# A change to a kernel

A Trainium2 kernel in raw Bass for eight cores. Each change is traced through the code before it is run; then its result is given, and at the end why.

## The inputs

From the reference program:

~~~python
kernel_name = 'mk_seq_postln_d1_jaxref_r8_8a362b'
~~~

The reference program's inputs, by name, type and shape, before any split over the cores:

~~~text
L0_attn_x: float32 [16, 512, 128]
L0_attn_Wq: float32 [128, 128]
L0_attn_bq: float32 [128]
L0_attn_Wk: float32 [128, 128]
L0_attn_bk: float32 [128]
L0_attn_Wv: float32 [128, 128]
L0_attn_bv: float32 [128]
L0_attn_Wo: float32 [128, 128]
L0_attn_bo: float32 [128]
L0_attn_Wks: float32 [128]
L0_attn_bks: float32 []
L0_ffn_gate_w: float32 [8, 128]
L0_ffn_w1: float32 [8, 128, 128]
L0_ffn_w2: float32 [8, 128, 128]
L0_ffn_w3: float32 [8, 128, 128]
L0_ffn_w1s: float32 [1, 128, 128]
L0_ffn_w2s: float32 [1, 128, 128]
L0_ffn_w3s: float32 [1, 128, 128]
~~~

## The kernel

This version passes the check below. Parts that the changes do not touch are left out, as marked.

~~~python
from contextlib import ExitStack
import numpy as np
import concourse.bass as bass
from concourse import mybir
ALU = mybir.AluOpType
ACT = mybir.ActivationFunctionType
F32 = mybir.dt.float32
BF16 = mybir.dt.bfloat16
F32R = mybir.dt.float32r
AX_X = mybir.AxisListType.X
CORES = 8
P = 128
BATCH, T, C = 16, 512, 128
SEQS = BATCH // CORES
HEADS = 16
HS = C // HEADS
KEEP = 64
QB = 64
NBLK = T // QB
NCAND = NBLK - 1
TURNS = SEQS * NBLK
EXPERTS = 8
NE = EXPERTS + 1
HIDDEN = 128
TILES = T // P
UNITS = 2
UT = SEQS * TILES // UNITS
UTOK = UT * P
SCALE = 1.0 / HS ** 0.5
EPS = 1e-5
MASKED = -1e30
KVS = 2 * C + 1
HALVES = 2
SLOTS = HEADS // HALVES
PAIRS = SLOTS // 2
GRP = 4
VW = C + 2 * HS
VRING = 3
KRING = 3
SHARED = EXPERTS
ORDER = [SHARED] + list(range(EXPERTS))
N_UP = UNITS * NE
BIG = -MASKED
CONST_PARTS = [("ident", P), ("before", P), ("seen", P), ("future", P), ("future0", P), ("minus_same", P),
# ... lines 45 to 64 left out
def post_ln_layer(nc, x, x_t, wq_t, bq, w_kvs, b_kvs, wo_t, bo, gate_t, w1, w3, w2, consts, out):
    gate_dram = nc.dram_tensor("gate_dram", (UNITS, EXPERTS, UTOK), F32, kind="Internal").ap()
    with ExitStack() as ctx:
        def sb(name, shape, dt=F32):
            return ctx.enter_context(nc.sbuf_tensor(name, shape, dt))
        def bank(name):
            return ctx.enter_context(nc.psum_tensor(name, [P, 512], F32))
        def sem(name):
            return ctx.enter_context(nc.semaphore(name))
# ... lines 74 to 97 left out
        wo2 = sb("wo2", [P, 2, C])
# ... lines 99 to 104 left out
        xn_sb = sb("xn_sb", [P, SEQS, TILES, C])
# ... lines 106 to 122 left out
        probs = sb("probs", [P, 2, HEADS, QB])
        rden = sb("rden", [P, 2, QB])
        attn = sb("attn", [P, SEQS, 2, 2, QB])
        z1 = sb("z1", [P, UNITS, UT, C])
        stats = sb("stats", [P, 2, UT, 6])
        mv = sb("mv", [P, 2, UT, 2])
        var = sb("var", [P, 2, UT])
        rstd = sb("rstd", [P, 2, UT])
        eps = sb("eps", [P, UT])
        warm = sb("warm", [P, UT])
        minus_half = sb("minus_half", [P, UT])
        x1 = sb("x1", [P, UNITS, UT, C])
# ... lines 135 to 146 left out
        gate_b = [sb("gate_b", [P, EXPERTS, UTOK]),
                  qbd_bf[:].rearrange("p s k j q -> p (s k j q)").bitcast(F32).rearrange("p (e t) -> p e t", e=EXPERTS)]
# ... lines 149 to 152 left out
        xe = sb("xe", [P, 2, UTOK])
        halves_of_x = q_hl[:].rearrange("p s k v q -> p s (k v q)").rearrange("p s (w t) -> p s w t", w=2)
        x_hi, x_lo = halves_of_x[:, :, 0, :], halves_of_x[:, :, 1, :]
        tanh_g = probs[:, 0].rearrange("p h q -> p (h q)").rearrange("p (b t) -> p b t", t=UTOK)
        hid = probs[:, 1].rearrange("p h q -> p (h q)").rearrange("p (b t) -> p b t", t=UTOK)
        z2 = z1
        y_sb = xn_sb[:].rearrange("p s t c -> p (s t) c").rearrange("p (u j) c -> p u j c", j=UT)
# ... lines 160 to 162 left out
        bank_o = bank("bank_o")
        bank_m = bank("bank_m")
# ... lines 165 to 167 left out
        xt_in = [sem(f"xt_in{s}") for s in range(SEQS)]
        xn_in = sem("xn_in")
        gate_out = sem("gate_out")
        gate_in = [sem("gate_in0"), sem("gate_in1")]
        y_out = sem("y_out")
        q_done, kv_done, tp_done, count_done = sem("q_done"), sem("kv_done"), sem("tp_done"), sem("count_done")
        a_done, b_done, o_done, y_done = sem("a_done"), sem("b_done"), sem("o_done"), sem("y_done")
# ... lines 175 to 179 left out
        bq_in, qbd_zeroed, wq_ready, wkvs_ready = sem("bq_in"), sem("qbd_zeroed"), sem("wq_ready"), sem("wkvs_ready")
        bias_ready, bias_new_zeroed, bias_new_ready = sem("bias_ready"), sem("bias_new_zeroed"), sem("bias_new_ready")
        x1t_ready, lexp_ready, gate_rows_ready = sem("x1t_ready"), sem("lexp_ready"), sem("gate_rows_ready")
        tanh_done, x_hi_ready, w_hi_ready = sem("tanh_done"), sem("x_hi_ready"), sem("w_hi_ready")
        wo2_ready = sem("wo2_ready")
        tables_ready, ones_zeroed = sem("tables_ready"), sem("ones_zeroed")
        qbf_ready, qhi_ready, q_lo_done = sem("qbf_ready"), sem("qhi_ready"), sem("q_lo_done")
        kvs_ready, ties_done, beats_ready = sem("kvs_ready"), sem("ties_done"), sem("beats_ready")
        perm_ready, mask_ready, max_ready = sem("perm_ready"), sem("mask_ready"), sem("max_ready")
        rden_done, attn_ready, z1_ready = sem("rden_done"), sem("attn_ready"), sem("z1_ready")
        stats_done, mv_ready, x1_ready = sem("stats_done"), sem("mv_ready"), sem("x1_ready")
        gate_step, lsub_ready, gate_ready = sem("gate_step"), sem("lsub_ready"), sem("gate_ready")
        gated_done, hid_ready, x_lo_ready = sem("gated_done"), sem("hid_ready"), [sem("x_lo_ready0"), sem("x_lo_ready1")]
        z2_ready, stats2_done, mv2_ready, y_ready = sem("z2_ready"), sem("stats2_done"), sem("mv2_ready"), sem("y_ready")
        half_set, vals_zeroed = sem("half_set"), sem("vals_zeroed")
        kt_lo_ready, kt_hi_ready, vals_ready = sem("kt_lo_ready"), sem("kt_hi_ready"), sem("vals_ready")
        weighted, res_ready, w_lo_ready = sem("weighted"), sem("res_ready"), sem("w_lo_ready")
        var_done, rstd_ready = sem("var_done"), sem("rstd_ready")
        var2_done, rstd2_ready, xe_ready = sem("var2_done"), sem("rstd2_ready"), sem("xe_ready")
        N_WQ, N_WEIGHTS = 2, 5
        GATES_FIRST = 2
        HALF_ROWS = [slice(P // HALVES * g, P // HALVES * (g + 1)) for g in range(HALVES)]
        FIRST = 2
        SPREAD = 16 * SLOTS
        ZEROING = 3
        W_PIECE = NE // 3
        W_PIECES = [(w, slice(e, e + W_PIECE)) for w in range(2) for e in range(0, NE, W_PIECE)]
        W_HI_AT, W_LO_AT = 7, 8
        BY_POOL = (6,)
        def wait(eng, s, count):
            if count > 0:
                eng.wait_ge(s, count)
        def turn_of(i):
            return i % SEQS, i // SEQS
        def cand_of(k):
            return max(k, 1)
        def nth(s, c):
            return SEQS * (c - 1) + s + 1
        def by_head_dim(ap):
            return ap.rearrange("p (g s d) -> p g d s", g=HALVES, s=SLOTS)
        def in_rows(ap):
            return ap.rearrange("p (g d s) -> p g d s", g=HALVES, s=SLOTS)
        def slot_rows(h):
            return slice(h, P, SLOTS)
        def nth_tile(s, t):
            return SEQS * t + s + 1
        def place(s, t):
            half = TILES // UNITS
            return t // half, half * s + t % half
        def mask_of(s, k):
            return mask0[:] if k == 0 else mask[:, s, k - 1, :]
        def banks_of(n):
            return bank_a if n % 2 == 0 else bank_b
        def x_of(n):
            return x1t[:, n // NE, :] if n % NE == 0 else xe[:, n % 2, :]
        block = ctx.enter_context(nc.Block())
        @block.sync
        def _(sp):
            sp.dma_start(xt_sb[:, 0, :], x_t[0]).then_inc(xt_in[0], 16)
            sp.dma_start(wkvs_in_sb[:], w_kvs).then_inc(wkvs_in, 16)
            sp.dma_start(table[:], consts).then_inc(table_in, 16)
            sp.dma_start(xt_sb[:, 1, :], x_t[1]).then_inc(xt_in[1], 16)
            for s in range(SEQS):
                sp.dma_start(xn_sb[:, s], x[s].rearrange("(t p) c -> p t c", p=P)).then_inc(xn_in, 16)
            sp.wait_ge(qbd_zeroed, ZEROING)
            for s in range(SEQS):
                sp.wait_ge(q_ready, s + 1)
                for h in range(SLOTS):
                    sp.dma_start(qbd_bf[slot_rows(h), s, FIRST:NBLK, h, :],
                                 q_bf[slot_rows(h), s, FIRST * QB:T].rearrange("p (k q) -> p k q", q=QB)
                                 ).then_inc(spread_bf_in[s], 16)
                sp.wait_ge(q_lo_done, s + 1)
                for h in range(SLOTS):
                    sp.dma_start(qbd_hl[slot_rows(h), s, FIRST:NBLK, :, h, :].rearrange("p k v q -> p (k v) q").bitcast(F32),
                                 q_hl[slot_rows(h), s, FIRST:NBLK].rearrange("p k v q -> p (k v) q").bitcast(F32)
                                 ).then_inc(spread_hl_in[s], 16)
            for dst, src in [(wo_in, wo_t), (gate_w[:], gate_t), (w_in[:, 0], w1), (w_in[:, 1], w3), (w2_sb[:], w2)]:
                sp.dma_start(dst, src).then_inc(weights_in, 16)
            for u in range(UNITS):
                sp.wait_ge(gate_rows_ready, u + 1)
                sp.dma_start(gate_dram[u], gate_rows[:]).then_inc(gate_out, 16)
                sp.wait_ge(gate_out, 16 * u + 16)
                if u == 0:
                    sp.wait_ge(w_lo_ready, len(W_PIECES))
                    sp.wait_ge(wo2_ready, 1)
                else:
                    sp.wait_ge(a_done, HALVES * TURNS)
                for part, e in enumerate((slice(0, GATES_FIRST), slice(GATES_FIRST, EXPERTS))):
                    sp.dma_start(gate_b[u][:, e, :].rearrange("p e t -> p (e t)"),
                                 gate_dram[u, e].rearrange("e t -> (e t)").partition_broadcast(P)
                                 ).then_inc(gate_in[part], 16)
            half = TILES // UNITS
            for u in range(UNITS):
                sp.wait_ge(y_ready, u + 1)
                for s in range(SEQS):
                    sp.dma_start(out[s].rearrange("(t p) c -> p t c", p=P)[:, half * u:half * (u + 1), :],
                                 y_sb[:, u, half * s:half * (s + 1), :]).then_inc(y_out, 16)
            sp.wait_ge(y_out, 16 * UNITS * SEQS)
        @block.gpsimd
        def _(pool):
# ... lines 280 to 287 left out
            def spread_lo(s):
                shape = [P, FIRST, SLOTS, QB]
                pool.tensor_tensor(
                    qbd_hl[:, s, 0:FIRST, 1], q_hl[:, s, 0:FIRST, 1].unsqueeze(2).to_broadcast(shape),
                    tables["head"].unsqueeze(1).unsqueeze(3).to_broadcast(shape), ALU.mult).then_inc(qlo_ready, 1)
            def chosen(s, c):
                pool.wait_ge(beats_ready, nth(s, c))
                wait(pool, kv_done, nth(s, c) - 1 if c > 1 else s)
                pool.tensor_scalar(perm[:], tables["slot"], wins[:], None, ALU.is_equal).then_inc(perm_ready, 1)
# ... lines 297 to 312 left out
            def weigh(i):
                pool.wait_ge(exp_done, HALVES * i + 2)
                e = probs[0:QB, i % 2]
                pool.tensor_tensor(e, e, tables["times"][0:QB, :].unsqueeze(1).to_broadcast([QB, HEADS, QB]),
                                   ALU.mult).then_inc(weighted, 1)
            def inverse_deviation(u, sets, moments_ready, added, ready):
                pool.wait_ge(moments_ready, u + 1)
                pool.tensor_tensor(var[:, sets], mv[:, sets, :, 1], eps[:], ALU.add).then_inc(added, 1)
                pool.wait_ge(added, u + 1)
                pool.tensor_tensor(rstd[:, sets], var[:, sets], minus_half[:], ALU.pow).then_inc(ready, 1)
            def scale_x(n):
                u, e = n // NE, n % NE
                if e == 0:
                    return
                if e in (1, 1 + GATES_FIRST):
                    pool.wait_ge(gate_in[0 if e == 1 else 1], 16 * u + 16)
                wait(pool, x_lo_ready[n % 2], n // 2)
                pool.tensor_tensor(x_of(n), x1t[:, u, :], gate_b[u][:, ORDER[e], :], ALU.mult).then_inc(xe_ready, 1)
            def lower_x(n):
                pool.wait_ge(x_hi_ready, n + 1)
                pool.tensor_tensor(x_lo[:, n % 2, :], x_of(n), x_hi[:, n % 2, :], ALU.subtract).then_inc(x_lo_ready[n % 2], 1)
            pool.wait_ge(table_in, 16)
            def begin(s):
                pool.wait_ge(q_lo_done, s + 1)
                spread_lo(s)
                spread_values(s, 1)
            begin(0)
            for i in range(TURNS + 2):
# ... lines 341 to 351 left out
                if i in (3, 4):
                    pool.wait_ge(bo_in, 16)
                    pool.wait_ge(xn_in, 16 * SEQS)
                    pool.tensor_tensor(xn_sb[:, i - 3], xn_sb[:, i - 3], bo_sb[:].unsqueeze(1).to_broadcast([P, TILES, C]),
                                       ALU.add).then_inc(res_ready, 1)
                if 0 <= i - W_LO_AT < len(W_PIECES):
                    w, of = W_PIECES[i - W_LO_AT]
                    pool.wait_ge(w_hi_ready, i - W_LO_AT + 1)
                    pool.tensor_tensor(w_lo[:, w, of, :], w_in[:, w, of, :], w_hi[:, w, of, :], ALU.subtract).then_inc(w_lo_ready, 1)
                if i == 11:
                    inverse_deviation(0, 0, mv_ready, var_done, rstd_ready)
            for n in range(N_UP):
                if n == 4:
                    inverse_deviation(1, 0, mv_ready, var_done, rstd_ready)
                if n == NE + 4:
                    inverse_deviation(0, 1, mv2_ready, var2_done, rstd2_ready)
                scale_x(n)
                if n - 1 in BY_POOL:
                    lower_x(n - 1)
            inverse_deviation(1, 1, mv2_ready, var2_done, rstd2_ready)
        @block.tensor
        def _(pe):
            def mm(out_, lhs, rhs, start=True, stop=True):
                return pe.matmul(out_, lhs, rhs, start=start, stop=stop, skip_group_check=True)
            m_read = [q_lo_done, 0]
            def use_bank_m(reader, count_after):
                wait(pe, *m_read)
                m_read[:] = reader, count_after
            def turn_bq():
                pe.wait_ge(bq_row_ready, 2)
                mm(bank_o[:, 0:1], bq_row[:], ones_row[:]).then_inc(bq_done, 1)
            def queries(s):
                pe.wait_ge(xt_in[s], 16)
                use_bank_m(q_lo_done, s + 1)
                mm(bank_m[:], wq_sb[:], xt_sb[:, s, :]).then_inc(q_done, 1)
            def project(s, c):
                if c == 1:
                    pe.wait_ge(xt_in[s], 16)
                    mm(bank_kv[s][:, 0:KVS], xt_sb[:, s, 0:P], wkvs_sb[:]).then_inc(kv_done, 1)
                    return
                pe.wait_ge(mask_ready, nth(s, c - 1))
                mm(bank_kv[s][KEEP:P, 0:KVS], xt_sb[:, s, QB * c:QB * (c + 1)], wkvs_sb[:])
                pe.wait_ge(perm_ready, nth(s, c - 1))
                mm(bank_kv[s][0:KEEP, 0:KVS], perm[:], kvs[:, s, (c - 1) % 2, :]).then_inc(kv_done, 1)
            def turn(s, c):
                pe.wait_ge(kvs_ready, nth(s, c))
                pe.transpose(bank_kv[s][:, 3 * P:4 * P], kvs[:, s, c % 2, 2 * C:KVS].to_broadcast([P, P]), ident)
                use_bank_m(kt_lo_ready, nth(s, c))
                pe.transpose(bank_m[:, 0:P], kvs[:, s, c % 2, 0:C], ident).then_inc(tp_done, 1)
            def count(s, c):
                pe.wait_ge(beats_ready, nth(s, c))
                mm(bank_kv[s][:, 3 * P:4 * P], seen_bf[:], beats[:], stop=False)
                mm(bank_kv[s][:, 3 * P:4 * P], ident_bf[:], future_bf[:], start=False).then_inc(count_done, 1)
# ... lines 405 to 450 left out
            def values(i):
                s, k = turn_of(i)
                c = cand_of(k)
                wait(pe, attn_ready, i)
                pe.wait_ge(vals_ready, nth(s, c))
                pe.wait_ge(exp_done, HALVES * i + 2)
                if k == 0:
                    pe.wait_ge(weighted, s + 1)
                for col in range(2):
                    for r in range(2):
                        for g in range(GRP):
                            rows = slice(32 * g, 32 * g + 32)
                            lhs = ones_pair[:, r, :] if col else vals[:, s, c % VRING, C * r + 32 * g:C * r + 32 * g + 32]
                            h = 4 * g + 2 * r
                            last = mm(bank_o[rows, P * col:P * (col + 1)], lhs,
                                      probs[:, i % 2, h:h + 2, :].rearrange("p h q -> p (h q)"),
                                      start=col == 0 and r == 0, stop=r == 1)
                last.then_inc(o_done, 1)
            def project_out(s, t):
                n = nth_tile(s, t)
                pe.wait_ge(attn_ready, SEQS * (2 * t + 1) + s + 1)
                if n == 1:
                    pe.wait_ge(wo2_ready, 1)
                use_bank_m(z1_ready, n)
                for h in range(2):
                    last = mm(bank_m[:, 0:C], attn[:, s, h].rearrange("p k q -> p (k q)"), wo2[:, h, :],
                              start=h == 0, stop=h == 1)
                last.then_inc(y_done, 1)
            def turn_x1(u):
                pe.wait_ge(x1_ready, u + 1)
                use_bank_m(x1t_ready, u + 1)
                for t in range(UT):
                    last = pe.transpose(bank_m[:, t * P:(t + 1) * P], x1[:, u, t, :], ident)
                last.then_inc(x1t_done, 1)
            def gate_logits(u):
                use_bank_m(lsub_ready, u + 1)
                for t in range(UT):
                    last = mm(bank_m[:, EXPERTS * t:EXPERTS * (t + 1)], x1t[:, u, t * P:(t + 1) * P], gate_w[:])
                last.then_inc(logit_done, 1)
            def turn_gates(u):
                pe.wait_ge(gate_ready, u + 1)
                use_bank_m(gate_rows_ready, u + 1)
                for t in range(UT):
                    last = pe.transpose(bank_m[0:EXPERTS, t * P:(t + 1) * P], gate[:, t, :], ident)
                last.then_inc(gatet_done, 1)
            def up(n):
                e = ORDER[n % NE]
                if n == 0:
                    pe.wait_ge(max_ready, HALVES * TURNS)
                    pe.wait_ge(w_lo_ready, len(W_PIECES))
                elif n == 1:
                    pe.wait_ge(exp_done, HALVES * TURNS)
                else:
                    pe.wait_ge(hid_ready, n - 1)
                pe.wait_ge(x_lo_ready[n % 2], n // 2 + 1)
                hi, lo = x_hi[:, n % 2, :], x_lo[:, n % 2, :]
                for w, (bank_, done) in enumerate(zip(banks_of(n), (g_done, u_done))):
                    mm(bank_[:], w_hi[:, w, e, :], hi, stop=False)
                    mm(bank_[:], w_hi[:, w, e, :], lo, start=False, stop=False)
                    mm(bank_[:], w_lo[:, w, e, :], hi, start=False).then_inc(done, 1)
            def down(n):
                u, e = n // NE, n % NE
                pe.wait_ge(hid_ready, n + 1)
                if e == 0:
                    pe.wait_ge(mask_ready, nth(SEQS - 1, NCAND))
                    pe.wait_ge(kt_lo_ready, nth(SEQS - 1, NCAND))
                for t in range(UT):
                    last = mm(bank_kv[u][:, t * C:(t + 1) * C], hid[:, n % 2, t * P:(t + 1) * P], w2_sb[:, ORDER[e], :],
                              start=e == 0 and t == 0, stop=e == NE - 1)
                if e == NE - 1:
                    last.then_inc(ffn_done, 1)
# ... lines 522 to 530 left out
            for i in range(TURNS + 2):
# ... lines 532 to 548 left out
                    turn(1, 1)
                if i < TURNS and k + 2 <= NCAND:
                    project(s, k + 2)
                if i >= TURNS:
                    up(i - TURNS)
                if i == 12:
                    turn_x1(0)
                if i == 13:
                    gate_logits(0)
                if i >= 2:
                    values(i - 2)
            project_out(0, TILES - 1)
            for n in range(N_UP):
                if 2 <= n + 1 < N_UP:
                    up(n + 1)
                if n == 0:
                    project_out(1, TILES - 1)
                down(n)
                if n == 2:
                    turn_x1(1)
                if n == 3:
                    gate_logits(1)
                if n == 5:
                    turn_gates(1)
        @block.scalar
        def _(act):
# ... lines 575 to 587 left out
            def queries(s):
                act.wait_ge(q_done, s + 1)
                act.activation(q_bf[:, s], bank_m[:], ACT.Identity, bias=bq_sb[:])
                act.activation(q_hl[:, s, :, 0, :], bank_m[:].rearrange("p (k q) -> p k q", q=QB), ACT.Identity,
                               bias=bq_sb[:]).then_inc(q_ready, 1)
            def keys(s, c):
                act.wait_ge(tp_done, nth(s, c))
                if c > KRING:
                    act.wait_ge(b_done, HALVES * (SEQS * (c - KRING) + s + 1))
                act.activation(kt_hi[:, s, c % KRING, :], bank_m[:, 0:P], ACT.Copy).then_inc(kt_hi_ready, 1)
                act.activation(kt_bf[:, s, c % KRING, :], bank_m[:, 0:P], ACT.Copy).then_inc(kt_ready, 1)
            def masks(s, c):
                act.wait_ge(count_done, nth(s, c))
                act.activation(mask[:, s, c - 1, :], bank_kv[s][:, 3 * P:4 * P], ACT.Relu, bias=too_many[:],
                               scale=BIG).then_inc(mask_ready, 1)
            def exps(i, g):
                act.wait_ge(b_done, HALVES * i + g + 1)
                act.activation(probs[:, i % 2, SLOTS * g:SLOTS * (g + 1)].rearrange("p h q -> p (h q)"),
                               bank_b[g][:], ACT.Exp, scale=SCALE).then_inc(exp_done, 1)
            def copy_x1t(u):
                act.wait_ge(x1t_done, u + 1)
                act.wait_ge(kv_done, nth(SEQS - 1, NCAND))
                act.activation(x1t[:, u], bank_m[:], ACT.Copy).then_inc(x1t_ready, 1)
            def exp_gates(u):
                act.wait_ge(lsub_ready, u + 1)
                act.activation(lexp[:], lsub[:], ACT.Exp).then_inc(lexp_ready, 1)
            def copy_gates(u):
                act.wait_ge(gatet_done, u + 1)
                wait(act, gate_out, 16 * u)
                act.activation(gate_rows[:], bank_m[0:EXPERTS, :], ACT.Copy).then_inc(gate_rows_ready, 1)
            def upper_x(n):
                if n < 2:
                    act.wait_ge(qhi_ready, SEQS)
                    act.wait_ge(qlo_ready, SEQS)
                    act.wait_ge(spread_hl_in[n], SPREAD)
                    act.wait_ge(b_done, HALVES * SEQS * FIRST)
                wait(act, u_done, n - 1)
                if n % NE:
                    act.wait_ge(xe_ready, n - n // NE)
                else:
                    act.wait_ge(x1t_ready, n // NE + 1)
                act.activation(x_hi[:, n % 2, :], x_of(n), ACT.Copy).then_inc(x_hi_ready, 1)
            def tanh(n):
                act.wait_ge(g_done, n + 1)
                if n < 2:
                    act.wait_ge(o_done, TURNS - 1)
                wait(act, hid_ready, n - 1)
                act.activation(tanh_g[:, n % 2], banks_of(n)[0][:], ACT.Tanh, scale=0.5).then_inc(tanh_done, 1)
            queries(0)
            keys(0, 1)
            queries(1)
            for i in range(TURNS + 1):
# ... lines 640 to 650 left out
                if i == 13:
                    exp_gates(0)
                if i == 12:
                    copy_x1t(0)
                if 0 <= i - W_HI_AT < len(W_PIECES):
                    w, of = W_PIECES[i - W_HI_AT]
                    act.wait_ge(weights_in, 16 * N_WEIGHTS)
                    act.activation(w_hi[:, w, of, :], w_in[:, w, of, :], ACT.Copy).then_inc(w_hi_ready, 1)
                if i == 13:
                    upper_x(0)
                if i == 15:
                    upper_x(1)
            for n in range(N_UP):
                if n < 2:
                    upper_x(n + 2)
                tanh(n)
                if 2 <= n < N_UP - 2:
                    upper_x(n + 2)
                if n == 3:
                    copy_x1t(1)
                if n == 4:
                    exp_gates(1)
                if n == 5:
                    copy_gates(1)
        @block.vector
        def _(dve):
# ... lines 677 to 695 left out
            def spread(from_, to, done):
                shape = [P, FIRST, SLOTS, QB]
                dve.tensor_tensor(to, from_.unsqueeze(2).to_broadcast(shape),
                                  tables["head"].unsqueeze(1).unsqueeze(3).to_broadcast(shape), ALU.mult).then_inc(done, 1)
            def spread_bf(s):
                spread(q_bf[:, s, 0:FIRST * QB].rearrange("p (k q) -> p k q", q=QB), qbd_bf[:, s, 0:FIRST], qbf_ready)
            def spread_hi(s):
                spread(q_hl[:, s, 0:FIRST, 0], qbd_hl[:, s, 0:FIRST, 0], qhi_ready)
            def split_q(s):
                dve.wait_ge(q_ready, s + 1)
                dve.scalar_tensor_tensor(q_hl[:, s, :, 1, :], bank_m[:].rearrange("p (k q) -> p k q", q=QB), bq_sb[:],
                                         q_hl[:, s, :, 0, :], ALU.add, ALU.subtract).then_inc(q_lo_done, 1)
            def split_keys(s, c):
                dve.wait_ge(kt_hi_ready, nth(s, c))
                dve.wait_ge(kt_ready, nth(s, c))
                dve.tensor_tensor(kt_lo[:, s, c % KRING, :], bank_m[:, 0:P], kt_hi[:, s, c % KRING, :],
                                  ALU.subtract).then_inc(kt_lo_ready, 1)
            def candidates(s, c):
                dve.wait_ge(kv_done, nth(s, c))
                if c > 2:
                    dve.wait_ge(vals_ready, nth(s, c - 2))
                bias = bias_all if c == 1 else bias_new
                if c == 2 and s == 0:
                    dve.wait_ge(bias_new_ready, 1)
                dve.tensor_tensor(kvs[:, s, c % 2, :], bank_kv[s][:, 0:KVS], bias[:], ALU.add).then_inc(kvs_ready, 1)
            def ranks(s, c):
                dve.wait_ge(tp_done, nth(s, c))
                own = kvs[:, s, c % 2, 2 * C:KVS]
                others = bank_kv[s][:, 3 * P:4 * P]
                dve.scalar_tensor_tensor(ties[:], others, own, tables["before"], ALU.is_equal, ALU.mult).then_inc(ties_done, 1)
                dve.wait_ge(ties_done, nth(s, c))
                wait(dve, count_done, nth(s, c) - 1)
                wait(dve, perm_ready, min(nth(s, c) - 1, SEQS * (NCAND - 1)))
                dve.scalar_tensor_tensor(beats[:], others, own, ties[:], ALU.is_lt, ALU.add,
                                         accum_out=wins[:]).then_inc(beats_ready, 1)
            def maxima(i):
                wait(dve, maxmask_ready, HALVES * (i - 1))
                for g in range(HALVES):
                    dve.wait_ge(a_done, HALVES * i + g + 1)
                    dve.tensor_reduce(rowmax[:, i % 2, g], bank_a[g][:].rearrange("p (a j) -> p a j", a=PAIRS),
                                      AX_X, ALU.max).then_inc(max_ready, 1)
            def normalise(i):
                s, k = turn_of(i)
                dve.wait_ge(o_done, i + 1)
                dve.reciprocal(rden[:].rearrange("p h q -> p (h q)"), bank_o[:, P:2 * P]).then_inc(rden_done, 1)
                dve.wait_ge(rden_done, i + 1)
                if k >= 2 and k % 2 == 0:
                    dve.wait_ge(y_done, nth_tile(s, k // 2 - 1))
                dve.tensor_tensor(attn[:, s, :, k % 2, :], bank_o[:, 0:P].rearrange("p (h q) -> p h q", h=2), rden[:],
                                  ALU.mult).then_inc(attn_ready, 1)
            def residual(s, t):
                u, j = place(s, t)
                n = nth_tile(s, t)
                dve.wait_ge(y_done, n)
                if t == 0:
                    dve.wait_ge(res_ready, s + 1)
                dve.tensor_tensor(z1[:, u, j, :], bank_m[:, 0:C], xn_sb[:, s, t, :], ALU.add).then_inc(z1_ready, 1)
            def moments(u, sets, z, summed, ready):
                for t in range(UT):
                    dve.bn_stats(stats[:, sets, t, :], z[:, t, :]).then_inc(summed, 1)
                dve.wait_ge(summed, UT * (u + 1))
                for t in range(UT):
                    last = dve.bn_aggr(mv[:, sets, t, :], stats[:, sets, t, :])
                last.then_inc(ready, 1)
            def norm1_moments(u):
                dve.wait_ge(z1_ready, UT * (u + 1))
                moments(u, 0, z1[:, u], stats_done, mv_ready)
            def norm1(u):
                dve.wait_ge(rstd_ready, u + 1)
                for t in range(UT):
                    last = dve.tensor_scalar(x1[:, u, t, :], z1[:, u, t, :], mv[:, 0, t, 0:1], rstd[:, 0, t:t + 1],
                                             ALU.subtract, ALU.mult)
                last.then_inc(x1_ready, 1)
            def norm2_moments(u):
                dve.wait_ge(ffn_done, u + 1)
                dve.tensor_tensor(z2[:, u], bank_kv[u][:].rearrange("p (t c) -> p t c", c=C), x1[:, u], ALU.add).then_inc(z2_ready, 1)
                dve.wait_ge(z2_ready, u + 1)
                moments(u, 1, z2[:, u], stats2_done, mv2_ready)
            def norm2(u):
                dve.wait_ge(rstd2_ready, u + 1)
                for t in range(UT):
                    last = dve.tensor_scalar(y_sb[:, u, t, :], z2[:, u, t, :], mv[:, 1, t, 0:1], rstd[:, 1, t:t + 1],
                                             ALU.subtract, ALU.mult)
                last.then_inc(y_ready, 1)
            over_e = [P, UT, EXPERTS]
            over_ee = [P, UT, EXPERTS, EXPERTS]
            GATE_STEPS = 9
            def gates_shift(u):
                logits = bank_m[:, 0:UT * EXPERTS].rearrange("p (t e) -> p t e", e=EXPERTS)
                dve.wait_ge(logit_done, u + 1)
                dve.tensor_reduce(lmax[:], logits, AX_X, ALU.max).then_inc(gate_step, 1)
                dve.wait_ge(gate_step, GATE_STEPS * u + 1)
                dve.tensor_tensor(lsub[:], logits, lmax[:].unsqueeze(2).to_broadcast(over_e),
                                  ALU.subtract).then_inc(lsub_ready, 1)
            def gate_chain(u, ins, at_):
                ins.then_inc(gate_step, 1)
                dve.wait_ge(gate_step, GATE_STEPS * u + at_)
            def pairs_of_scores():
                return score[:].unsqueeze(2).to_broadcast(over_ee), score[:].unsqueeze(3).to_broadcast(over_ee)
            def gates_softmax(u):
                dve.wait_ge(lexp_ready, u + 1)
                gate_chain(u, dve.tensor_reduce(lsum[:], lexp[:], AX_X, ALU.add), 2)
                gate_chain(u, dve.reciprocal(linv[:], lsum[:]), 3)
                gate_chain(u, dve.tensor_tensor(score[:], lexp[:], linv[:].unsqueeze(2).to_broadcast(over_e), ALU.mult), 4)
                other, own = pairs_of_scores()
                gate_chain(u, dve.tensor_tensor(equal[:], other, own, ALU.is_equal), 5)
                ee = equal[:].rearrange("p t e f -> p t (e f)")
                gate_chain(u, dve.tensor_tensor(ee, ee, tables["lower8"].unsqueeze(1).to_broadcast(
                    [P, UT, EXPERTS ** 2]), ALU.mult), 6)
            def gates_choose(u):
                other, own = pairs_of_scores()
                gate_chain(u, dve.tensor_tensor(better[:], other, own, ALU.is_gt), 7)
                gate_chain(u, dve.tensor_tensor(better[:], better[:], equal[:], ALU.add), 8)
                gate_chain(u, dve.tensor_reduce(rank8[:], better[:], AX_X, ALU.add), 9)
                dve.scalar_tensor_tensor(gate[:], rank8[:], 1.5, score[:], ALU.is_lt, ALU.mult).then_inc(gate_ready, 1)
            def lower_x(n):
                dve.wait_ge(x_hi_ready, n + 1)
                dve.tensor_tensor(x_lo[:, n % 2, :], x_of(n), x_hi[:, n % 2, :], ALU.subtract).then_inc(x_lo_ready[n % 2], 1)
            def hidden(n):
                dve.wait_ge(tanh_done, n + 1)
                gated = tanh_g[:, n % 2]
                bank_of_g, bank_of_u = banks_of(n)
                dve.scalar_tensor_tensor(gated, gated, 1.0, bank_of_g[:], ALU.add, ALU.mult).then_inc(gated_done, 1)
                dve.wait_ge(u_done, n + 1)
                dve.wait_ge(gated_done, n + 1)
                dve.scalar_tensor_tensor(hid[:, n % 2, :], gated, 0.5, bank_of_u[:], ALU.mult, ALU.mult).then_inc(hid_ready, 1)
            dve.wait_ge(bias_in, 32)
            dve.tensor_copy(in_rows(bias_all[:, 0:C]), by_head_dim(bias_k_in[:])).then_inc(bias_ready, 1)
            dve.wait_ge(bias_ready, 1)
# ... lines 825 to 832 left out
            for i in range(TURNS + 2):
                s, k = turn_of(i)
                if i < TURNS and k < NCAND:
                    ranks(s, k + 1)
                if 1 <= i and turn_of(i - 1)[1] + 2 <= NCAND:
                    split_keys(turn_of(i - 1)[0], turn_of(i - 1)[1] + 2)
                if i > TURNS:
                    lower_x(2)
                if i >= 3:
                    normalise(i - 3)
                if i < TURNS:
                    maxima(i)
                if i == 12:
                    norm1(0)
                if i == 13:
                    gates_shift(0)
                if i == 0:
# ... lines 850 to 854 left out
                    candidates(s, k + 2)
                if i >= 4 and turn_of(i - 4)[1] % 2 == 1:
                    residual(turn_of(i - 4)[0], turn_of(i - 4)[1] // 2)
                if i == 5:
                    dve.wait_ge(weights_in, 16 * N_WEIGHTS)
                    for h in range(2):
                        last = dve.tensor_scalar(wo2[:, h, :], wo_in, tables["odd"][:, h:h + 1], None, ALU.mult)
                    last.then_inc(wo2_ready, 1)
                if i == 11:
                    norm1_moments(0)
                if i == 13:
                    gates_softmax(0)
                    gates_choose(0)
                if i == 14:
                    lower_x(0)
                if i == 16:
                    lower_x(1)
            lower_x(3)
            normalise(TURNS - 1)
            residual(0, TILES - 1)
            for n in range(N_UP):
                hidden(n)
                if n == 0:
                    residual(1, TILES - 1)
                if 2 <= n < N_UP - 2 and n + 2 not in BY_POOL:
                    lower_x(n + 2)
                if n == 0:
                    norm1_moments(1)
                if n == 1:
                    norm1(1)
                if n == 3:
                    gates_shift(1)
                if n == 4:
# ... lines 888 to 895 left out
def kernel(**inputs):
# ... lines 897 to 920 left out
    args = [nc.dram_tensor(n, v.shape, mybir.dt.from_np(v.dtype), kind="ExternalInput").ap() for n, v in maps[0].items()]
    args.append(nc.dram_tensor("out_y", (SEQS, T, C), F32, kind="ExternalOutput").ap())
# ... lines 923 to 926 left out
~~~

## The check

Each version is built for the chip and then run in the instruction-level simulator with its race detector on. The run must end, and the outputs must be finite and agree with the reference within bounds. A version can fail by a data race, a semaphore race, a deadlock, NaN or inf, wrong values, a read of memory that it has not written, or a refusal by the build. The simulator fills memory that was never written with NaN and refuses most reads of bytes that still belong to an earlier tile.

## Change 1, to the kernel above

~~~diff
--- before.py
+++ after.py
@@ -128,6 +128,7 @@
         mv = sb("mv", [P, 2, UT, 2])
         var = sb("var", [P, 2, UT])
         rstd = sb("rstd", [P, 2, UT])
+        shift = sb("shift", [P, UT])
         eps = sb("eps", [P, UT])
         warm = sb("warm", [P, UT])
         minus_half = sb("minus_half", [P, UT])
@@ -153,7 +154,7 @@
         xe = sb("xe", [P, 2, UTOK])
         halves_of_x = q_hl[:].rearrange("p s k v q -> p s (k v q)").rearrange("p s (w t) -> p s w t", w=2)
         x_hi, x_lo = halves_of_x[:, :, 0, :], halves_of_x[:, :, 1, :]
-        tanh_g = probs[:, 0].rearrange("p h q -> p (h q)").rearrange("p (b t) -> p b t", t=UTOK)
+        silu_g = probs[:, 0].rearrange("p h q -> p (h q)").rearrange("p (b t) -> p b t", t=UTOK)
         hid = probs[:, 1].rearrange("p h q -> p (h q)").rearrange("p (b t) -> p b t", t=UTOK)
         z2 = z1
         y_sb = xn_sb[:].rearrange("p s t c -> p (s t) c").rearrange("p (u j) c -> p u j c", j=UT)
@@ -168,7 +169,7 @@
         xt_in = [sem(f"xt_in{s}") for s in range(SEQS)]
         xn_in = sem("xn_in")
         gate_out = sem("gate_out")
-        gate_in = [sem("gate_in0"), sem("gate_in1")]
+        gate_in = [[sem(f"gate_in{u}_{e}") for e in range(EXPERTS)] for u in range(UNITS)]
         y_out = sem("y_out")
         q_done, kv_done, tp_done, count_done = sem("q_done"), sem("kv_done"), sem("tp_done"), sem("count_done")
         a_done, b_done, o_done, y_done = sem("a_done"), sem("b_done"), sem("o_done"), sem("y_done")
@@ -180,16 +181,16 @@
         bq_in, qbd_zeroed, wq_ready, wkvs_ready = sem("bq_in"), sem("qbd_zeroed"), sem("wq_ready"), sem("wkvs_ready")
         bias_ready, bias_new_zeroed, bias_new_ready = sem("bias_ready"), sem("bias_new_zeroed"), sem("bias_new_ready")
         x1t_ready, lexp_ready, gate_rows_ready = sem("x1t_ready"), sem("lexp_ready"), sem("gate_rows_ready")
-        tanh_done, x_hi_ready, w_hi_ready = sem("tanh_done"), sem("x_hi_ready"), sem("w_hi_ready")
+        silu_done, x_hi_ready, w_hi_ready = sem("silu_done"), sem("x_hi_ready"), sem("w_hi_ready")
         wo2_ready = sem("wo2_ready")
         tables_ready, ones_zeroed = sem("tables_ready"), sem("ones_zeroed")
         qbf_ready, qhi_ready, q_lo_done = sem("qbf_ready"), sem("qhi_ready"), sem("q_lo_done")
         kvs_ready, ties_done, beats_ready = sem("kvs_ready"), sem("ties_done"), sem("beats_ready")
         perm_ready, mask_ready, max_ready = sem("perm_ready"), sem("mask_ready"), sem("max_ready")
         rden_done, attn_ready, z1_ready = sem("rden_done"), sem("attn_ready"), sem("z1_ready")
-        stats_done, mv_ready, x1_ready = sem("stats_done"), sem("mv_ready"), sem("x1_ready")
+        stats_done, mv_ready, x1_ready, shift_ready = sem("stats_done"), sem("mv_ready"), sem("x1_ready"), sem("shift_ready")
         gate_step, lsub_ready, gate_ready = sem("gate_step"), sem("lsub_ready"), sem("gate_ready")
-        gated_done, hid_ready, x_lo_ready = sem("gated_done"), sem("hid_ready"), [sem("x_lo_ready0"), sem("x_lo_ready1")]
+        hid_ready, x_lo_ready = sem("hid_ready"), [sem("x_lo_ready0"), sem("x_lo_ready1")]
         z2_ready, stats2_done, mv2_ready, y_ready = sem("z2_ready"), sem("stats2_done"), sem("mv2_ready"), sem("y_ready")
         half_set, vals_zeroed = sem("half_set"), sem("vals_zeroed")
         kt_lo_ready, kt_hi_ready, vals_ready = sem("kt_lo_ready"), sem("kt_hi_ready"), sem("vals_ready")
@@ -197,7 +198,6 @@
         var_done, rstd_ready = sem("var_done"), sem("rstd_ready")
         var2_done, rstd2_ready, xe_ready = sem("var2_done"), sem("rstd2_ready"), sem("xe_ready")
         N_WQ, N_WEIGHTS = 2, 5
-        GATES_FIRST = 2
         HALF_ROWS = [slice(P // HALVES * g, P // HALVES * (g + 1)) for g in range(HALVES)]
         FIRST = 2
         SPREAD = 16 * SLOTS
@@ -226,6 +226,8 @@
         def place(s, t):
             half = TILES // UNITS
             return t // half, half * s + t % half
+        def y_bank(s, t):
+            return bank_o if (s, t) == (SEQS - 1, TILES - 1) else bank_m
         def mask_of(s, k):
             return mask0[:] if k == 0 else mask[:, s, k - 1, :]
         def banks_of(n):
@@ -264,10 +266,8 @@
                     sp.wait_ge(wo2_ready, 1)
                 else:
                     sp.wait_ge(a_done, HALVES * TURNS)
-                for part, e in enumerate((slice(0, GATES_FIRST), slice(GATES_FIRST, EXPERTS))):
-                    sp.dma_start(gate_b[u][:, e, :].rearrange("p e t -> p (e t)"),
-                                 gate_dram[u, e].rearrange("e t -> (e t)").partition_broadcast(P)
-                                 ).then_inc(gate_in[part], 16)
+                for e in range(EXPERTS):
+                    sp.dma_start(gate_b[u][:, e, :], gate_dram[u, e].partition_broadcast(P)).then_inc(gate_in[u][e], 16)
             half = TILES // UNITS
             for u in range(UNITS):
                 sp.wait_ge(y_ready, u + 1)
@@ -315,8 +315,10 @@
                 e = probs[0:QB, i % 2]
                 pool.tensor_tensor(e, e, tables["times"][0:QB, :].unsqueeze(1).to_broadcast([QB, HEADS, QB]),
                                    ALU.mult).then_inc(weighted, 1)
-            def inverse_deviation(u, sets, moments_ready, added, ready):
-                pool.wait_ge(moments_ready, u + 1)
+            def inverse_deviation(u, sets, moments_ready, per_unit, added, ready):
+                pool.wait_ge(moments_ready, per_unit * (u + 1))
+                if sets == 0:
+                    wait(pool, x1_ready, u)
                 pool.tensor_tensor(var[:, sets], mv[:, sets, :, 1], eps[:], ALU.add).then_inc(added, 1)
                 pool.wait_ge(added, u + 1)
                 pool.tensor_tensor(rstd[:, sets], var[:, sets], minus_half[:], ALU.pow).then_inc(ready, 1)
@@ -324,8 +326,7 @@
                 u, e = n // NE, n % NE
                 if e == 0:
                     return
-                if e in (1, 1 + GATES_FIRST):
-                    pool.wait_ge(gate_in[0 if e == 1 else 1], 16 * u + 16)
+                pool.wait_ge(gate_in[u][ORDER[e]], 16)
                 wait(pool, x_lo_ready[n % 2], n // 2)
                 pool.tensor_tensor(x_of(n), x1t[:, u, :], gate_b[u][:, ORDER[e], :], ALU.mult).then_inc(xe_ready, 1)
             def lower_x(n):
@@ -359,16 +360,16 @@
                     pool.wait_ge(w_hi_ready, i - W_LO_AT + 1)
                     pool.tensor_tensor(w_lo[:, w, of, :], w_in[:, w, of, :], w_hi[:, w, of, :], ALU.subtract).then_inc(w_lo_ready, 1)
                 if i == 11:
-                    inverse_deviation(0, 0, mv_ready, var_done, rstd_ready)
+                    inverse_deviation(0, 0, mv_ready, UT, var_done, rstd_ready)
             for n in range(N_UP):
-                if n == 4:
-                    inverse_deviation(1, 0, mv_ready, var_done, rstd_ready)
+                if n == 3:
+                    inverse_deviation(1, 0, mv_ready, UT, var_done, rstd_ready)
                 if n == NE + 4:
-                    inverse_deviation(0, 1, mv2_ready, var2_done, rstd2_ready)
+                    inverse_deviation(0, 1, mv2_ready, 1, var2_done, rstd2_ready)
                 scale_x(n)
                 if n - 1 in BY_POOL:
                     lower_x(n - 1)
-            inverse_deviation(1, 1, mv2_ready, var2_done, rstd2_ready)
+            inverse_deviation(1, 1, mv2_ready, 1, var2_done, rstd2_ready)
         @block.tensor
         def _(pe):
             def mm(out_, lhs, rhs, start=True, stop=True):
@@ -471,9 +472,10 @@
                 pe.wait_ge(attn_ready, SEQS * (2 * t + 1) + s + 1)
                 if n == 1:
                     pe.wait_ge(wo2_ready, 1)
-                use_bank_m(z1_ready, n)
+                if n < SEQS * TILES:
+                    use_bank_m(z1_ready, n)
                 for h in range(2):
-                    last = mm(bank_m[:, 0:C], attn[:, s, h].rearrange("p k q -> p (k q)"), wo2[:, h, :],
+                    last = mm(y_bank(s, t)[:, 0:C], attn[:, s, h].rearrange("p k q -> p (k q)"), wo2[:, h, :],
                               start=h == 0, stop=h == 1)
                 last.then_inc(y_done, 1)
             def turn_x1(u):
@@ -549,8 +551,8 @@
                     turn(1, 1)
                 if i < TURNS and k + 2 <= NCAND:
                     project(s, k + 2)
-                if i >= TURNS:
-                    up(i - TURNS)
+                if i == TURNS:
+                    up(0)
                 if i == 12:
                     turn_x1(0)
                 if i == 13:
@@ -558,17 +560,17 @@
                 if i >= 2:
                     values(i - 2)
             project_out(0, TILES - 1)
+            up(1)
+            project_out(1, TILES - 1)
             for n in range(N_UP):
                 if 2 <= n + 1 < N_UP:
                     up(n + 1)
-                if n == 0:
-                    project_out(1, TILES - 1)
                 down(n)
+                if n == 1:
+                    turn_x1(1)
                 if n == 2:
-                    turn_x1(1)
-                if n == 3:
                     gate_logits(1)
-                if n == 5:
+                if n == 4:
                     turn_gates(1)
         @block.scalar
         def _(act):
@@ -604,6 +606,13 @@
                 act.wait_ge(b_done, HALVES * i + g + 1)
                 act.activation(probs[:, i % 2, SLOTS * g:SLOTS * (g + 1)].rearrange("p h q -> p (h q)"),
                                bank_b[g][:], ACT.Exp, scale=SCALE).then_inc(exp_done, 1)
+            def norm1(u):
+                act.wait_ge(shift_ready, u + 1)
+                act.wait_ge(rstd_ready, u + 1)
+                for t in range(UT):
+                    last = act.activation(x1[:, u, t, :], z1[:, u, t, :], ACT.Identity, bias=shift[:, t:t + 1],
+                                          scale=rstd[:, 0, t:t + 1])
+                last.then_inc(x1_ready, 1)
             def copy_x1t(u):
                 act.wait_ge(x1t_done, u + 1)
                 act.wait_ge(kv_done, nth(SEQS - 1, NCAND))
@@ -627,12 +636,12 @@
                 else:
                     act.wait_ge(x1t_ready, n // NE + 1)
                 act.activation(x_hi[:, n % 2, :], x_of(n), ACT.Copy).then_inc(x_hi_ready, 1)
-            def tanh(n):
+            def silu(n):
                 act.wait_ge(g_done, n + 1)
                 if n < 2:
                     act.wait_ge(o_done, TURNS - 1)
                 wait(act, hid_ready, n - 1)
-                act.activation(tanh_g[:, n % 2], banks_of(n)[0][:], ACT.Tanh, scale=0.5).then_inc(tanh_done, 1)
+                act.activation(silu_g[:, n % 2], banks_of(n)[0][:], ACT.Silu).then_inc(silu_done, 1)
             queries(0)
             keys(0, 1)
             queries(1)
@@ -651,6 +660,7 @@
                 if i == 13:
                     exp_gates(0)
                 if i == 12:
+                    norm1(0)
                     copy_x1t(0)
                 if 0 <= i - W_HI_AT < len(W_PIECES):
                     w, of = W_PIECES[i - W_HI_AT]
@@ -663,12 +673,14 @@
             for n in range(N_UP):
                 if n < 2:
                     upper_x(n + 2)
-                tanh(n)
+                silu(n)
                 if 2 <= n < N_UP - 2:
                     upper_x(n + 2)
+                if n == 1:
+                    norm1(1)
+                if n == 2:
+                    copy_x1t(1)
                 if n == 3:
-                    copy_x1t(1)
-                if n == 4:
                     exp_gates(1)
                 if n == 5:
                     copy_gates(1)
@@ -749,28 +761,30 @@
                 dve.wait_ge(y_done, n)
                 if t == 0:
                     dve.wait_ge(res_ready, s + 1)
-                dve.tensor_tensor(z1[:, u, j, :], bank_m[:, 0:C], xn_sb[:, s, t, :], ALU.add).then_inc(z1_ready, 1)
-            def moments(u, sets, z, summed, ready):
-                for t in range(UT):
-                    dve.bn_stats(stats[:, sets, t, :], z[:, t, :]).then_inc(summed, 1)
-                dve.wait_ge(summed, UT * (u + 1))
-                for t in range(UT):
-                    last = dve.bn_aggr(mv[:, sets, t, :], stats[:, sets, t, :])
-                last.then_inc(ready, 1)
-            def norm1_moments(u):
-                dve.wait_ge(z1_ready, UT * (u + 1))
-                moments(u, 0, z1[:, u], stats_done, mv_ready)
-            def norm1(u):
+                dve.tensor_tensor(z1[:, u, j, :], y_bank(s, t)[:, 0:C], xn_sb[:, s, t, :], ALU.add).then_inc(z1_ready, 1)
+            def tile_moments(s, t):
+                u, j = place(s, t)
+                n = nth_tile(s, t)
+                dve.wait_ge(z1_ready, n)
+                if s == 0 and t == TILES // UNITS:
+                    dve.wait_ge(shift_ready, 1)
+                dve.bn_stats(stats[:, 0, j, :], z1[:, u, j, :]).then_inc(stats_done, 1)
+                dve.wait_ge(stats_done, n)
+                dve.bn_aggr(mv[:, 0, j, :], stats[:, 0, j, :]).then_inc(mv_ready, 1)
+            def shift1(u):
                 dve.wait_ge(rstd_ready, u + 1)
-                for t in range(UT):
-                    last = dve.tensor_scalar(x1[:, u, t, :], z1[:, u, t, :], mv[:, 0, t, 0:1], rstd[:, 0, t:t + 1],
-                                             ALU.subtract, ALU.mult)
-                last.then_inc(x1_ready, 1)
+                wait(dve, x1_ready, u)
+                dve.scalar_tensor_tensor(shift[:], mv[:, 0, :, 0], -1.0, rstd[:, 0], ALU.mult, ALU.mult).then_inc(shift_ready, 1)
             def norm2_moments(u):
                 dve.wait_ge(ffn_done, u + 1)
                 dve.tensor_tensor(z2[:, u], bank_kv[u][:].rearrange("p (t c) -> p t c", c=C), x1[:, u], ALU.add).then_inc(z2_ready, 1)
                 dve.wait_ge(z2_ready, u + 1)
-                moments(u, 1, z2[:, u], stats2_done, mv2_ready)
+                for t in range(UT):
+                    dve.bn_stats(stats[:, 1, t, :], z2[:, u, t, :]).then_inc(stats2_done, 1)
+                dve.wait_ge(stats2_done, UT * (u + 1))
+                for t in range(UT):
+                    last = dve.bn_aggr(mv[:, 1, t, :], stats[:, 1, t, :])
+                last.then_inc(mv2_ready, 1)
             def norm2(u):
                 dve.wait_ge(rstd2_ready, u + 1)
                 for t in range(UT):
@@ -812,13 +826,9 @@
                 dve.wait_ge(x_hi_ready, n + 1)
                 dve.tensor_tensor(x_lo[:, n % 2, :], x_of(n), x_hi[:, n % 2, :], ALU.subtract).then_inc(x_lo_ready[n % 2], 1)
             def hidden(n):
-                dve.wait_ge(tanh_done, n + 1)
-                gated = tanh_g[:, n % 2]
-                bank_of_g, bank_of_u = banks_of(n)
-                dve.scalar_tensor_tensor(gated, gated, 1.0, bank_of_g[:], ALU.add, ALU.mult).then_inc(gated_done, 1)
+                dve.wait_ge(silu_done, n + 1)
                 dve.wait_ge(u_done, n + 1)
-                dve.wait_ge(gated_done, n + 1)
-                dve.scalar_tensor_tensor(hid[:, n % 2, :], gated, 0.5, bank_of_u[:], ALU.mult, ALU.mult).then_inc(hid_ready, 1)
+                dve.tensor_tensor(hid[:, n % 2, :], silu_g[:, n % 2], banks_of(n)[1][:], ALU.mult).then_inc(hid_ready, 1)
             dve.wait_ge(bias_in, 32)
             dve.tensor_copy(in_rows(bias_all[:, 0:C]), by_head_dim(bias_k_in[:])).then_inc(bias_ready, 1)
             dve.wait_ge(bias_ready, 1)
@@ -836,14 +846,14 @@
                     ranks(s, k + 1)
                 if 1 <= i and turn_of(i - 1)[1] + 2 <= NCAND:
                     split_keys(turn_of(i - 1)[0], turn_of(i - 1)[1] + 2)
+                if i >= 3:
+                    normalise(i - 3)
                 if i > TURNS:
                     lower_x(2)
-                if i >= 3:
-                    normalise(i - 3)
                 if i < TURNS:
                     maxima(i)
                 if i == 12:
-                    norm1(0)
+                    shift1(0)
                 if i == 13:
                     gates_shift(0)
                 if i == 0:
@@ -855,13 +865,12 @@
                     candidates(s, k + 2)
                 if i >= 4 and turn_of(i - 4)[1] % 2 == 1:
                     residual(turn_of(i - 4)[0], turn_of(i - 4)[1] // 2)
+                    tile_moments(turn_of(i - 4)[0], turn_of(i - 4)[1] // 2)
                 if i == 5:
                     dve.wait_ge(weights_in, 16 * N_WEIGHTS)
                     for h in range(2):
                         last = dve.tensor_scalar(wo2[:, h, :], wo_in, tables["odd"][:, h:h + 1], None, ALU.mult)
                     last.then_inc(wo2_ready, 1)
-                if i == 11:
-                    norm1_moments(0)
                 if i == 13:
                     gates_softmax(0)
                     gates_choose(0)
@@ -869,19 +878,18 @@
                     lower_x(0)
                 if i == 16:
                     lower_x(1)
-            lower_x(3)
             normalise(TURNS - 1)
             residual(0, TILES - 1)
+            residual(1, TILES - 1)
+            tile_moments(0, TILES - 1)
+            tile_moments(1, TILES - 1)
+            lower_x(3)
             for n in range(N_UP):
+                if n == 1:
+                    shift1(1)
                 hidden(n)
-                if n == 0:
-                    residual(1, TILES - 1)
                 if 2 <= n < N_UP - 2 and n + 2 not in BY_POOL:
                     lower_x(n + 2)
-                if n == 0:
-                    norm1_moments(1)
-                if n == 1:
-                    norm1(1)
                 if n == 3:
                     gates_shift(1)
                 if n == 4:
~~~

### Trace

1. The diff, in order.
- New SBUF buffer `shift` [P, UT].
- `tanh_g` becomes `silu_g`, over the same bytes of `probs[:, 0]`.
- `gate_in` becomes 16 semaphores, one per unit and expert.
- `tanh_done` becomes `silu_done`; `gated_done` and `GATES_FIRST` go; `shift_ready` is new.
- `y_bank` sends tile (1, 3) to `bank_o`.
- SP issues eight gate DMAs per unit.
- Pool: `inverse_deviation` gains `per_unit` and a wait on `x1_ready`; `scale_x` waits per expert; the unit 1 call moves from n = 4 to n = 3.
- PE: `project_out` may skip `use_bank_m`; `up(1)` and `project_out(1, 3)` move out of the loops; `turn_x1(1)`, `gate_logits(1)`, `turn_gates(1)` come one trip earlier.
- ScalarE gains `norm1`, replaces Tanh by Silu, and moves `copy_x1t(1)` and `exp_gates(1)` earlier.
- VectorE: moments per tile, `shift1`, a shorter `hidden`, and a new order at the tail.

2. Sizes and operands. UT = 2*4/2 = 4, so `shift` adds 16 bytes a partition. A gate DMA has source `gate_dram[u, e]`, 512 floats broadcast to [128, 512], and destination `gate_b[u][:, e, :]`, also [128, 512]. Fourteen more gate semaphores, one for `shift_ready` and one fewer for `gated_done` add 14. The printed lists, at roughly a hundred, are far from the 256 the Trainium skill gives in its overview; left-out lines 175 to 179 hold others.

3. Gates. Which semaphore covers each read? `ORDER[e]` for e = 1..8 is 0..7, and `pool.wait_ge(gate_in[u][ORDER[e]], 16)` names the DMA that writes that row. One DMA raises each semaphore, to exactly 16, so partial completions of two DMAs cannot mix. The waits before unit 0 and unit 1 DMAs (`w_lo_ready`, `wo2_ready`, `a_done`) stay.

4. Per-tile moments. Residuals run at i = 6, 7, 10, 11, 14, 15 and twice after the loop, giving n = 1..8 in order. `tile_moments` waits `z1_ready >= n`, increments `stats_done`, waits n, then aggregates. Unit 0 ends with `mv_ready` 4 at i = 11; Pool waits 4*1. Unit 1 ends at 8; Pool waits 4*2. Does tile (0, 2), at i = 14, overwrite `mv[:, 0, 0]` while unit 0 still needs it? Pool's read precedes `rstd_ready` 1, `shift1(0)` waits for that and reads the mean, and tile (0, 2) waits `shift_ready` 1. The old aggregation's read of `stats` lies behind `mv_ready` 4 on the same chain. Ordered.

5. `shift` and `rstd`. `shift1` computes (mean * -1.0) * rstd, and ScalarE's scale-and-bias form gives z1*rstd - mean*rstd, the old result. Bias and scale are [P, 1] pointers, which the Trainium skill's ScalarE page allows. Could unit 1 overwrite values that `norm1(0)` is reading? Pool's `wait(pool, x1_ready, u)` and VectorE's `wait(dve, x1_ready, u)` both require 1, raised after the last activation of unit 0. For u = 0 neither needs a wait.

6. `x1` is now written by ScalarE but still read by VectorE in `norm2_moments`, which has no `x1_ready` wait. It waits `ffn_done` u+1. PE raises this after `turn_x1(u)`, which waited `x1_ready` u+1: unit 0 at i = 12, unit 1 at n = 1, well before `down(8)` and `down(17)`. The same path orders ScalarE's reads of `z1` before `z2`, the same bytes, is written. Closed transitively.

7. Turn 12. ScalarE runs `norm1(0)` then `copy_x1t(0)`. The former needs `shift_ready` 1 from VectorE's i = 12, at the old `norm1` place, and the latter already waited on PE's transpose of x1. No later ScalarE work is needed by that chain beyond what was needed before. No new cycle in the printed lines.

8. `bank_o` for tile (1, 3). `values(15)` and `normalise(15)` used it last. `project_out(1, 3)` waits `attn_ready` 2*7+1+1 = 16, so that read is complete. Its first matmul has start=True; the residual waits `y_done` 8 and reads `bank_o`. `m_read` stays at (`z1_ready`, 7), so `turn_x1(1)` waits for the last reader of `bank_m`, `residual(0, 3)`. No bank conflict.

9. Deadlock at the tail.
- PE, i = 16: `up(0)`, `values(14)`. VectorE, i = 17: `normalise(14)` gives `attn_ready` 15, then `lower_x(2)`, needing `upper_x(2)`, which needs `u_done` 1 and `xe_ready` 2. Both are available.
- PE: `values(15)`, `project_out(0, 3)` (`attn_ready` 15), `up(1)` (`x_lo_ready[1]` 1, from `lower_x(1)` at i = 16), `project_out(1, 3)`.
- VectorE: both residuals and moments reach `mv_ready` 8. Pool at n = 3 needs exactly that, then runs `scale_x(3)`.
- ScalarE's `upper_x(3)` needs `xe_ready` 3 and `u_done` 2; VectorE's `lower_x(3)` follows the moments. Had it stayed ahead of them a cycle would exist; the new order avoids it.
- VectorE: `hidden(0)`, `shift1(1)` (`rstd_ready` 2). ScalarE has issued `silu(1)` and enters `norm1(1)`. PE: `down(0)`, `up(2)`, `down(1)`, `turn_x1(1)`.

10. Later trips. ScalarE n = 2: `silu(2)` and `upper_x(4)` need `up(2)`, then `copy_x1t(1)` needs `turn_x1(1)`. PE n = 2: `up(3)`, `down(2)`, `gate_logits(1)`. VectorE n = 3: `hidden(3)`, `lower_x(5)`, `gates_shift(1)`; ScalarE's `exp_gates(1)` follows `silu(3)` and `upper_x(5)`, which that VectorE work needs. `turn_gates(1)` sits after `up(5)`, so VectorE can pass `hidden(5)` even if the left-out lines place the choice at n = 5. It cannot be later: `copy_gates(1)` already preceded `silu(6)` in the passing kernel. Last trip n = 17: `up` stops at 17, `down(17)` raises `ffn_done` 2.

11. Silu. (tanh(g/2)+1)*g*0.5 equals silu(g), so the product agrees. `silu(n)` waits `hid_ready` n-1, protecting the slot `hidden(n-2)` read; slot 0 also waits `o_done` 15, so `values(14)` is done with `probs[:, 0]`. `hidden(0)` comes after `normalise(15)`, so `hid` may take `probs[:, 1]`. `up(n)` rewrites the g bank only after `hid_ready` n-1, which implies `silu_done`. `hidden` has one PSUM input. Silu is among the listed functions; its table switches cost time only.

12. Forecast: a pass. The riskiest new access is VectorE's read of the ScalarE-written `x1`, closed by `turn_x1`'s `pe.wait_ge(x1_ready, u + 1)` ahead of `ffn_done`. The next is the Pool wait for eight moments, closed by placing `lower_x(3)` after them. Residual doubt lies in the left-out lines and in how Silu is evaluated.

Verdict before the run: it passes the check (chance of passing: 82 in 100).

### Result

The version passed the check.

## Why change 1 passed

A near version failed with a semaphore race:

~~~text
SemaphoreRace: SP (I-124) increments semaphore 121:gate_in7 from 16 to 32 and is not ordered after Pool (I-378)'s wait for it >= 16, which can be met by SP (I-112) (incremented it to 16) and also by this update: on hardware the wait may pass after either.
~~~

From that version to this one:

~~~diff
--- before.py
+++ after.py
@@ -170,5 +170,5 @@
         xn_in = sem("xn_in")
         gate_out = sem("gate_out")
-        gate_in = [sem(f"gate_in{e}") for e in range(EXPERTS)]
+        gate_in = [[sem(f"gate_in{u}_{e}") for e in range(EXPERTS)] for u in range(UNITS)]
         y_out = sem("y_out")
         q_done, kv_done, tp_done, count_done = sem("q_done"), sem("kv_done"), sem("tp_done"), sem("count_done")
@@ -268,5 +268,5 @@
                     sp.wait_ge(a_done, HALVES * TURNS)
                 for e in range(EXPERTS):
-                    sp.dma_start(gate_b[u][:, e, :], gate_dram[u, e].partition_broadcast(P)).then_inc(gate_in[e], 16)
+                    sp.dma_start(gate_b[u][:, e, :], gate_dram[u, e].partition_broadcast(P)).then_inc(gate_in[u][e], 16)
             half = TILES // UNITS
             for u in range(UNITS):
@@ -327,5 +327,5 @@
                 if e == 0:
                     return
-                pool.wait_ge(gate_in[ORDER[e]], 16 * u + 16)
+                pool.wait_ge(gate_in[u][ORDER[e]], 16)
                 wait(pool, x_lo_ready[n % 2], n // 2)
                 pool.tensor_tensor(x_of(n), x1t[:, u, :], gate_b[u][:, ORDER[e], :], ALU.mult).then_inc(xe_ready, 1)
~~~

The gate loads are where the near version broke. Splitting them by expert moves Pool's last gate wait of unit 0 from n = 3 to n = 8. `gate_in[u][ORDER[e]]` gives each load its own semaphore, so a wait for 16 has one possible source.

In the near version both units share `gate_in[e]`. SP issues the unit 1 loads after `gate_rows_ready` 2, raised by `copy_gates(1)` at ScalarE's n = 5. Before it, at that trip, ScalarE issued `upper_x(7)`, which waits `xe_ready` 7. That covers Pool's waits through n = 7, experts 0 to 6. Expert 7 is waited for at n = 8 (`ORDER[8]` is 7), which this chain does not reach. That matches the message, which names `gate_in7` alone, raised from 16 to 32, against Pool's wait for 16. The rule behind the message: an increment that a `>=` wait does not count, but that could meet it in place of a counted one, must be ordered after that wait or after the increments that the wait counts; here it is ordered after neither.

The passing kernel shared `gate_in[part]` across units, but its unit 0 waits stood at n = 1 and n = 3, both ahead of the increment that makes `xe_ready` 3, for which `upper_x(3)` waits, hence before `copy_gates(1)`.

The Trainium skill's DMA page adds that two DMAs in flight on one semaphore can mix partial counts; this kernel was not run on a chip.

The trace in hindsight. The forecast was right. Step 3 decided it: one DMA per semaphore, raised once to 16, so the wait has a single source. It did not trace the ordering chain that makes sharing across units unsafe for expert 7, which the near version shows. Step 2 is false in "at roughly a hundred": the printed names after the change make 84 semaphores, 16 of them `gate_in`; the limit argument is unaffected. Step 9's claim holds on recount: `lower_x(3)` ahead of the moments would wait, through `xe_ready` 3 and Pool's `mv_ready` 8, on itself. Step 10 leaned on left-out lines for where the unit 1 gate choice sits, and step 12 doubted how Silu is evaluated; the pass settles both for the simulator only.

To carry over. When one DMA is split into several with later waits, find the last wait on each semaphore and check that the next increment of that semaphore is ordered after it or after the increments it counts; if neither holds, give each use its own.
